# A change to a kernel

A Trainium2 kernel in raw Bass. Each change is traced through the code before it is run; then its result is given, and at the end why.

## The inputs

From the reference program:

~~~python
kernel_name = 'mk_prb_d2_jaxref_r8_2739e7'
~~~

The reference program's inputs, by name, type and shape:

~~~text
L0_attn_hidden_states: float32 [4, 512, 256]
L0_attn_w_qkv: float32 [768, 256]
L0_attn_b_qkv: float32 [768]
L0_attn_w_out: float32 [256, 256]
L0_attn_b_out: float32 [256]
L0_ffn_gate_weight: float32 [16, 256]
L0_ffn_w_gate: float32 [16, 256, 176]
L0_ffn_w_up: float32 [16, 256, 176]
L0_ffn_w_down: float32 [16, 176, 256]
L0_ffn_ws_gate: float32 [256, 352]
L0_ffn_ws_up: float32 [256, 352]
L0_ffn_ws_down: float32 [352, 256]
L1_attn_w_qkv: float32 [384, 256]
L1_attn_b_qkv: float32 [384]
L1_attn_w_out: float32 [256, 256]
L1_attn_b_out: float32 [256]
L1_ffn_W1: float32 [7, 256, 256]
L1_ffn_Wg: float32 [7, 256, 256]
L1_ffn_W2: float32 [7, 256, 256]
L1_ffn_Ws1: float32 [256, 256]
L1_ffn_Wsg: float32 [256, 256]
L1_ffn_Ws2: float32 [256, 256]
L1_ffn_gate_w: float32 [256, 7]
L1_ffn_gate_b: float32 [7]
L1_ffn_biases: float32 [7]
~~~

## The kernel

This version passes the check below. Parts that the changes do not touch are left out, as marked.

~~~python
import concourse.bass as bass
from concourse import mybir
from contextlib import ExitStack
P = 128
B, S, H = 4, 512, 256
T = B * S
TT = T // P
KH = H // P
QT = S // P
E0, TOP0, F0, FS0 = 16, 4, 176, 352
E1, TOP1, F1 = 7, 3, 256
NF0, G0 = 5, 5
NF1, G1 = 4, 4
WC = 2 * KH * P
WT = WC + H
WS = WT + P
NG, R, HD = 8, 4, 8
EPS = 1e-5
LN_COLS = 2 * (E0 + 1)
LN_COLS1 = 2 * (E1 + 1)
AW0 = KH * 3 * H + KH * H + KH * E0
AW1 = KH * (H + 2 * NG * HD) + KH * H + KH * (E1 + 1)
NSELQ = 2 * 4 * P
NSELK = 2 * NG * P
GATE_STEPS = 12
CF = P + 1 + E0 * E0 + E1 * E1 + R
BF = 6 + 3 + 2 * E1 + 2 * H
def program(nc, x_in, aw0_in, aw1_in, sel_in, ffn0_in, ffn1_in, const_in, bias_in, out):
# ... lines 29 to 31 left out
    with ctx:
# ... lines 33 to 40 left out
        wt = sb("wt", [P, T], f32r)
        raw = sb("raw", [P, NF0 * WS])
        awr = sb("awr", [P, max(2 * AW0, 2 * AW1 + NSELQ + NSELK)], f32r)
# ... lines 44 to 53 left out
        work_r = sb("work_r", [P, 13824], f32r)
        work_f = sb("work_f", [P, 7760])
        psum = ctx.enter_context(nc.psum_tensor("psum", [P, 8, 512], f32))
# ... lines 57 to 64 left out
        def carve(tensor):
            at = [0]
# ... lines 67 to 110 left out
        rec = tf(QT * R)
# ... lines 112 to 117 left out
        for nf in (NF0, NF1):
# ... lines 119 to 123 left out
        compared = [[work_f[:, a + i * n:a + (i + 1) * n] for i in range(2)]
# ... lines 125 to 127 left out
        s_raw, s_split, s_wh = sem("s_raw"), sem("s_split"), sem("s_wh")
        s_dve, s_xb, s_ve, s_rt = sem("s_dve"), sem("s_xb"), sem("s_ve"), sem("s_rt")
        s_xn, s_xnT, s_xh, s_xl = sem("s_xn"), sem("s_xnT"), sem("s_xh"), sem("s_xl")
        s_lg, s_ex, s_exd = sem("s_lg"), sem("s_ex"), sem("s_exd")
        s_gw, s_gt, s_wt = sem("s_gw"), sem("s_gt"), sem("s_wt")
        s_lc, s_g0, s_g1 = sem("s_lc"), sem("s_g0"), sem("s_g1")
        a_pj, a_hi, a_lo, a_vt, a_vx = sem("a_pj"), sem("a_hi"), sem("a_lo"), sem("a_vt"), sem("a_vx")
# ... lines 135 to 140 left out
        b_pj, b_kv, b_hi, b_lo, b_vt, b_va = (sem(n) for n in ("b_pj", "b_kv", "b_hi", "b_lo", "b_vt", "b_va"))
        b_sq, b_qs, b_sk, b_ks, b_sn, b_mx = (sem(n) for n in ("b_sq", "b_qs", "b_sk", "b_ks", "b_sn", "b_mx"))
        b_m1, b_m2, b_mt, b_qm, b_st, b_ex = (sem(n) for n in ("b_m1", "b_m2", "b_mt", "b_qm", "b_st", "b_ex"))
        b_km = sem("b_km")
        b_pv, b_ot, b_ox, b_rc, b_on, b_nt = (sem(n) for n in ("b_pv", "b_ot", "b_ox", "b_rc", "b_on", "b_nt"))
        b_nh, b_nl, b_o, b_y = (sem(n) for n in ("b_nh", "b_nl", "b_o", "b_y"))
        block = ctx.enter_context(nc.Block())
        SPLIT_A0 = 1
        SPLIT_F0 = SPLIT_A0
        SPLIT_A1 = SPLIT_F0 + G0 * NF0 + 1
# ... lines 151 to 158 stand in the diff
                sp.dma_start(x[:, b * QT:(b + 1) * QT, :],
                             x_in[b * S:(b + 1) * S, :].rearrange("(t p) h -> p t h", p=P)).then_inc(s_x[b], 16)
            sp.dma_start(const[:], const_in).then_inc(s_c, 16)
            sp.dma_start(bias[:], bias_in).then_inc(s_c, 16)
            sp.dma_start(raw[:, 0:AW0], aw0_in).then_inc(s_raw, 16)
            with sp.Fori(0, G0) as g:
                sp.wait_ge(s_split, g * NF0 + SPLIT_F0)
                sp.dma_start(raw[:], ffn0_in[bass.ts(g, P), :]).then_inc(s_raw, 16)
            sp.wait_ge(s_split, SPLIT_F0 + G0 * NF0)
            sp.dma_start(raw[:, 0:AW1], aw1_in).then_inc(s_raw, 16)
            sp.dma_start(raw[:, AW1:AW1 + NSELQ + NSELK], sel_in).then_inc(s_raw, 16)
            with sp.Fori(0, G1) as g:
                sp.wait_ge(s_split, g * NF1 + SPLIT_F1)
                sp.dma_start(raw[:, 0:NF1 * WS], ffn1_in[bass.ts(g, P), :]).then_inc(s_raw, 16)
            for b in range(B):
                sp.wait_ge(f_y[1], (G1 - 1) * B + b + 2)
# ... lines 175 to 178 left out
        def _(pool):
# ... lines 180 to 190 left out
            def add_bias(layer):
                pool.wait_ge(s_xn, (layer + 1) * TT)
                nc.gpsimd.tensor_tensor(x[:], x[:], bo[layer].unsqueeze(1).broadcast_to([P, TT, H]),
                                        ALU.add).then_inc(s_xb, 1)
            def split_tile(layer, f, wh):
                fw_hi, fw_lo = fw[layer]
                high(fw_hi[:, f, :], raw[:, f * WS:(f + 1) * WS]).then_inc(s_wh, 1)
                pool.wait_ge(s_wh, wh)
                nc.gpsimd.tensor_tensor(fw_lo[:, f, :], raw[:, f * WS:f * WS + WT],
                                        fw_hi[:, f, 0:WT].bitcast(f32), ALU.subtract).then_inc(s_split, 1)
# ... lines 201 to 208 left out
            for g in range(1, G0):
                pool.wait_ge(s_raw, g * 16 + 2 * 16)
                for f in range(NF0):
                    pool.wait_ge(f_dn[0], g * (B * NF0) + (f + 1 - NF0))
                    split_tile(0, f, g * NF0 + (1 + f + 1))
            pool.wait_ge(s_raw, (G0 + 3) * 16)
            high(awr[:, 0:AW1], raw[:, 0:AW1]).then_inc(s_wh, 1)
            pool.wait_ge(s_wh, 1 + G0 * NF0 + 1)
            high(awr[:, 2 * AW1:2 * AW1 + NSELQ + NSELK], raw[:, AW1:AW1 + NSELQ + NSELK])
            nc.gpsimd.tensor_tensor(awr[:, AW1:2 * AW1], raw[:, 0:AW1], awr[:, 0:AW1].bitcast(f32),
                                    ALU.subtract).then_inc(s_split, 1)
            for b in range(B):
                root(1, b)
            def key_copies(b, g):
                pool.wait_ge(b_ks, b * NG + (g + 1))
# ... lines 224 to 234 left out
            pool.wait_ge(s_raw, (G0 + 4) * 16)
# ... lines 236 to 241 left out
            for g in range(1, G1):
                pool.wait_ge(s_raw, g * 16 + (G0 + 4) * 16)
                for f in range(NF1):
                    pool.wait_ge(f_dn[1], g * (B * NF1) + (f + 1 - NF1))
                    split_tile(1, f, g * NF1 + (2 + G0 * NF0 + f + 1))
        @block.tensor
        def _(pe):
# ... lines 249 to 252 left out
            def tokens_t(layer, b):
                pe.wait_ge(s_xn, layer * TT + (b + 1) * QT)
                for k in range(KH):
                    for t in range(QT):
                        ins = nc.tensor.transpose(psum[:, xt_bank(layer, b, k), t * P:(t + 1) * P],
                                                  xn[:, b * QT + t, k * P:(k + 1) * P], ident)
                    ins.then_inc(s_xnT, 1)
            def logits(layer, b, o):
                gate_hi, gate_lo = (w0_hi[2], w0_lo[2]) if layer == 0 else (w1_hi[2], w1_lo[2])
                tok = slice(b * S, (b + 1) * S)
                for k in range(KH):
                    ins = mm3(o, gate_hi[k], gate_lo[k], xt_hi[:, k, tok], xt_lo[:, k, tok], k == 0, k == KH - 1)
                ins.then_inc(s_lg, 1)
# ... lines 266 to 272 left out
            def to_tokens(bank, y_hi, y_lo, w_hi, w_lo, first, last):
                for t in range(QT):
                    tok = slice(t * P, (t + 1) * P)
                    ins = mm3(psum[:, bank + t // 2, (t % 2) * H:(t % 2 + 1) * H], y_hi[:, tok], y_lo[:, tok],
                              w_hi, w_lo, first and t % 2 == 0, last and t % 2 == 1)
                return ins
# ... lines 279 to 288 stand in the diff
                rows = LN_COLS1 if layer else LN_COLS
                def up(j, g, g_off):
                    k, f = j // nf, j % nf
                    pe.wait_ge(s_split, g * nf + (split0 + f + 1 + g_off * nf))
                    if not (isinstance(g, int) and j < 2):
                        pe.wait_ge(h, g * nt + (j - 1 + g_off * nt))
                    tok = slice(k * S, (k + 1) * S)
                    for c in range(2):
                        for i in range(KH):
# ... lines 298 to 303 stand in the diff
                    k, f = j // nf, j % nf
                    pe.wait_ge(lo, g * nt + (j + 1))
                    if f == 0:
                        pe.wait_ge(yf, g * B + (k + 1))
                    to_tokens(6, h_hi[:, j % 4, :], h_lo[:, j % 4, :], fw_hi[:, f, WC:WT], fw_lo[:, f, WC:WT],
                              f == 0, f == nf - 1).then_inc(dn, 1)
                up(0, 0, 0)
                up(1, 0, 0)
                with pe.Fori(0, groups - 1) as g:
# ... lines 313 to 318 left out
                for j in range(nt):
                    if j + 2 < nt:
                        up(j + 2, groups - 1, 0)
# ... lines 322 to 333 left out
            def values_by_key0(b1):
# ... lines 335 to 340 left out
            def attention0(b, last):
                pe.wait_ge(a_lo, b * 4 + 4)
                for t in range(QT):
                    if t == 2:
                        pe.wait_ge(a_y, b + 1)
                    for i in range(KH):
                        q = slice(t * P, (t + 1) * P)
                        ins = mm3(psum[:, t, :], qk_hi[:, i, q], qk_lo[:, i, q], qk_hi[:, 2 + i, :],
                                  qk_lo[:, 2 + i, :], i == 0, i == KH - 1)
                    ins.then_inc(a_sc, 1)
# ... lines 351 to 359 stand in the diff
                if not last:
                    project0(4, 6, b + 1, 2)
# ... lines 362 to 367 left out
                if not last:
# ... lines 369 to 375 left out
            pe.wait_ge(s_split, SPLIT_A0)
            pe.wait_ge(s_xl, 4)
            project0(0, 4, 0, 0)
            tokens_t(0, B - 1)
            for b in range(B):
                if b % 2 == 0:
                    pe.wait_ge(s_xl, 6 + b)
                logits(0, b, psum[:, 4 + b, :])
# ... lines 384 to 388 left out
            pe.wait_ge(a_lo, 4)
            with pe.Fori(0, B - 1) as b:
# ... lines 391 to 399 stand in the diff
                    ins = mm3(o, w1_hi[0][:, i, n * P:(n + 1) * P], w1_lo[0][:, i, n * P:(n + 1) * P],
                              xt_hi[:, i, bass.ts(b1, S)], xt_lo[:, i, bass.ts(b1, S)], i == 0, i == KH - 1)
                ins.then_inc(b_pj, 1)
            def values_by_key(o):
                for t in range(QT):
                    ins = nc.tensor.transpose(o[:, t * P:(t + 1) * P], kv[:, t * P:(t + 1) * P], ident)
                ins.then_inc(b_vt, 1)
            def stack_q(g):
                nc.tensor.matmul(psum[:, 0, :], selq[:, 0, g % 4, :], qc_hi[:, g % NG // 4, :], start=True, stop=False)
                nc.tensor.matmul(psum[:, 0, :], selq[:, 1, g % 4, :], qc_lo[:, g % NG // 4, :],
                                 start=False, stop=True).then_inc(b_sq, 1)
            def stack_k(g):
                nc.tensor.matmul(psum[:, 0, :], selk[0:64, 0, g % NG, :], kc_hi[0:64, :], start=True, stop=False)
                nc.tensor.matmul(psum[:, 0, :], selk[0:64, 1, g % NG, :], kc_lo[0:64, :],
                                 start=False, stop=True).then_inc(b_sk, 1)
            def scores(b, g, i):
                if not (isinstance(b, int) and b * NG + g == 0 and i < 2):
# ... lines 417 to 428 left out
            def values(b, g, t):
# ... lines 430 to 432 left out
                if t == 0 and g == 0:
                    pe.wait_ge(b_va, b + 1)
# ... lines 435 to 449 left out
            TRANSPOSED = (0, 1, 3, 4, 8, 9, 12, 14)
            VALUED = (6, 10)
# ... lines 452 to 457 stand in the diff
                            pe.wait_ge(b_km, b * NG + (s + 1))
                    if front:
# ... lines 460 to 462 left out
                    if back:
                        if i in TRANSPOSED:
# ... lines 465 to 504 stand in the diff
                    maxima_t(b, s)
                if back:
                    values(b, s - 1, QT - 1)
            def sequence(b, last):
# ... lines 509 to 514 stand in the diff
                outputs_t(b, NG - 1)
# ... lines 516 to 551 stand in the diff
                        ins = nc.tensor.transpose(psum[:, 2 * b + k, t * P:(t + 1) * P],
                                                  on[:, b * QT + t, k * P:(k + 1) * P], ident)
                    ins.then_inc(b_nt, 1)
            for b in range(B):
                tok = slice(b * S, (b + 1) * S)
                pe.wait_ge(b_nl, 2 * b + 2)
                for i in range(KH):
# ... lines 559 to 566 stand in the diff
                return nc.scalar.copy(o, i)
            def high_parts(layer, b):
                for k in range(KH):
                    act.wait_ge(s_xnT, layer * 2 * B + b * KH + k + 1)
                    copy(xt_hi[:, k, b * S:(b + 1) * S], psum[:, xt_bank(layer, b, k), :]).then_inc(s_xh, 1)
# ... lines 572 to 576 left out
            def logits(layer, b, o):
                act.wait_ge(s_lg, layer * B + b + 1)
                copy(lt[layer][:, b, :], o).then_inc(s_lt, 1)
            def gating_exp(ne, count, n):
                act.wait_ge(s_ex, count)
                nc.scalar.activation(pr[:, 0:n, 0:ne], pr[:, 0:n, 0:ne], ACT.Exp).then_inc(s_exd, 1)
# ... lines 583 to 589 stand in the diff
                def group(g, norms):
                    for j in range(nt):
                        act.wait_ge(gu, g * nt + (j + 1))
                        nc.scalar.activation(sg[:, j % 2, :], psum[:, j % 2, :], ACT.Silu).then_inc(s, 1)
                        act.wait_ge(h, g * nt + (j + 1))
                        copy(h_hi[:, j % 4, :], hh[:, j % 2, :]).then_inc(hi, 1)
                        if norms and nf < j < nt - nf and j % nf == 3:
                            normalised(1, j // nf - 1)
                with act.Fori(0, groups - 1) as g:
                    group(g, False)
                group(groups - 1, layer == 0)
            for b in range(B):
# ... lines 602 to 608 stand in the diff
                for n in range(4):
                    act.wait_ge(a_pj, b1 * 6 + (n + 1))
                    nc.scalar.activation(qk_hi[:, n, :], psum[:, o0 + n, :], ACT.Identity, bias=bq0[:, n:n + 1]).then_inc(a_hi, 1)
            def values_projected(b1, o0):
                for n in (4, 5):
                    act.wait_ge(a_pj, b1 * 6 + (n + 1))
                    nc.scalar.activation(vt[:, n - 4, :], psum[:, o0 + n - 4, :], ACT.Identity, bias=bq0[:, n:n + 1]).then_inc(a_vt, 1)
            def values_by_key0(b1):
                for c in range(2):
                    act.wait_ge(a_vx, b1 * 2 + (c + 1))
                    copy(v_hi[:, 2 * c:2 * c + 2, :], psum[:, 6 + c, :].rearrange("p (t h) -> p t h", h=H)).then_inc(a_vh, 1)
            def attention0(b, last):
# ... lines 621 to 624 left out
                if not last:
                    projections(b + 1, 4)
                for t in range(QT):
                    act.wait_ge(a_pt, b * QT + (t + 1))
                    copy(p_hi[:, :, t * P:(t + 1) * P], psum[:, 4 + t, :].rearrange("p (c q) -> p c q", q=P)).then_inc(a_ph, 1)
                gating_exp(E0, b + 1, QT)
                if not last:
                    values_projected(b + 1, 2)
                for c in range(KH):
                    act.wait_ge(a_cx, b * 2 + (c + 1))
                    copy(c_hi[:, c, :], psum[:, c, :]).then_inc(a_ch, 1)
                if not last:
# ... lines 637 to 639 left out
            high_parts(0, B - 1)
            for b in range(B):
                logits(0, b, psum[:, 4 + b, :])
            values_projected(0, 4)
            values_by_key0(0)
            with act.Fori(0, B - 1) as b:
                attention0(b, False)
# ... lines 647 to 654 stand in the diff
                    nc.scalar.activation(kv[:], o, ACT.Identity, bias=bq1[:, 2:3]).then_inc(b_kv, 1)
                    nc.scalar.activation(kc_hi[:], o, ACT.Identity, bias=bq1[:, 2:3]).then_inc(b_hi, 1)
            def stack_q(b, g):
                act.wait_ge(b_sq, b * NG + (g + 1))
                copy(qs[g % 2], psum[:, 0, :]).then_inc(b_qs, 1)
            def stack_k(b, g):
                act.wait_ge(b_sk, b * NG + (g + 1))
                if g >= 1:
                    act.wait_ge(b_km, b * NG + g)
                nc.scalar.activation(ks, psum[:, 0, :], ACT.Identity, bias=kone).then_inc(b_ks, 1)
            def stage(b, s, last):
                back, stacks = s >= 1, not (last and s >= NG - 1)
                following = not last and s >= 1
                if last and s == NG:
                    gating_exp(E1, B + 1, TT)
                for t in range(QT):
                    if back:
                        g = s - 1
                        for h in range(2):
                            act.wait_ge(b_st, b * (2 * NG * QT) + ((g * QT + t) * 2 + h + 1))
                            if g * QT + t >= 2:
                                act.wait_ge(b_pv, b * (NG * QT) + (g * QT + t - 1))
                            nc.scalar.activation(pt[t % 2][:, 2 * h:2 * h + 2, :], psum[:, 3 + 2 * h:5 + 2 * h, :],
                                                 ACT.Exp, scale=float(HD) ** -0.5).then_inc(b_ex, 1)
                    if following and s == NG - 1:
                        if t == 0:
                            compact(2, b + 1, psum[:, 0, :])
                        if t == 1:
                            stack_q(b, s + 1)
                        if t == 2:
                            stack_k(b, s + 1)
                    elif stacks:
                        if t == 0:
                            stack_q(b, s + 1)
                        if t == 1:
                            stack_k(b, s + 1)
                        if t == 2 and following and s in (NG - 3, NG - 2):
                            compact(s - (NG - 3), b + 1, psum[:, 0, :])
                if back:
                    act.wait_ge(b_pv, b * (NG * QT) + s * QT)
                    if s >= 2:
                        act.wait_ge(b_ox, b * NG + (s - 1))
                    copy(ot[:], psum[:, 7, :]).then_inc(b_ot, 1)
# ... lines 698 to 715 stand in the diff
            for s in range(1, NG + 1):
                stage(B - 1, s, True)
            gating_weights(1)
            for n in range(2 * B):
                act.wait_ge(b_nt, n + 1)
                b, k = n // KH, n % KH
                copy(on_hi[:, k, b * S:(b + 1) * S], psum[:, n, :]).then_inc(b_nh, 1)
            feed_forward(1, NF1, G1)
        @block.vector
        def _(dve):
# ... lines 726 to 750 left out
            def low_parts(layer, b):
                for k in range(KH):
                    dve.wait_ge(s_xh, layer * 2 * B + b * KH + k + 1)
                    tok = slice(b * S, (b + 1) * S)
                    v.tensor_tensor(xt_lo[:, k, tok], psum[:, xt_bank(layer, b, k), :], xt_hi[:, k, tok].bitcast(f32),
                                    ALU.subtract).then_inc(s_xl, 1)
            def take_logits(layer, ne):
# ... lines 758 to 762 left out
                logits = psum[:, 4:8, :].rearrange("p b (t e) -> p (b t) e", e=P)[:, :, 0:ne]
                if layer == 0:
                    v.tensor_copy(lg[:, :, 0:ne], logits).then_inc(s_lc, 1)
                else:
                    v.tensor_tensor(lg[:, :, 0:ne], logits, gate_b.unsqueeze(1).broadcast_to([P, TT, ne]),
                                    ALU.add).then_inc(s_lc, 1)
                dve.wait_ge(s_lc, layer + 1)
            def gating(layer, ne, top, count, tiles, n, chain, base):
                step = [0]
                assert layer == 1 or n == QT
# ... lines 773 to 776 left out
                ne1 = ne + 1
                l, p, rk = lg[:, tiles, 0:ne], pr[:, 0:n, 0:ne], rank[:, 0:n, 0:ne]
                if layer == 0:
                    l = rank[:, QT:2 * QT, 0:ne]
                sm5, sm6, sm7 = (rs[:, i, 0:n] for i in (5, 6, 7))
                col = lambda c: c.unsqueeze(2).broadcast_to([P, n, ne])
                def exponents():
                    if layer == 0:
# ... lines 785 to 791 stand in the diff
                    then(v.tensor_tensor(p, p, col(sm7), ALU.mult))
                    ca, cb = (c[:, 0:n * ne * ne].rearrange("p (t a b) -> p t a b", a=ne, b=ne) for c in compared[layer])
                    if layer == 1:
                        then(v.tensor_tensor(l, p, route_b.unsqueeze(1).broadcast_to([P, n, ne]), ALU.add))
                    low = (low0, low1)[layer].rearrange("p (a b) -> p a b", b=ne).unsqueeze(1).broadcast_to([P, n, ne, ne])
                    other = l.unsqueeze(2).broadcast_to([P, n, ne, ne])
                    own = l.unsqueeze(3).broadcast_to([P, n, ne, ne])
                    v.tensor_tensor(ca, other, own, ALU.is_gt)
# ... lines 800 to 805 stand in the diff
                    if layer == 1:
                        then(v.reduce_sum(sm6, p, AX.X))
                        then(v.reciprocal(sm7, sm6))
                        then(v.tensor_tensor(p, p, col(sm7), ALU.mult))
                    g = gw[:, 0:TT * 2 * ne1].rearrange("p (t c) -> p t c", c=2 * ne1)[:, tiles, :]
# ... lines 811 to 817 stand in the diff
            def feed_forward(layer, nf, groups):
                gu, s, sp_, h, hi, lo, dn, yf = (q[layer] for q in (f_gu, f_s, f_p, f_h, f_hi, f_lo, f_dn, f_y))
                nt = B * nf
                v.memset(rs[:, 7, 0:1], 0.0).then_inc(yf, 1)
                def add_outputs(g, k):
                    dve.wait_ge(dn, g * nt + (k + 1) * nf)
                    add_to_tokens(slice(k % B * QT, (k % B + 1) * QT), 6).then_inc(yf, 1)
                def group(g, first, norms):
                    for j in range(nt):
                        dve.wait_ge(s, g * nt + (j + 1))
                        v.tensor_tensor(su[:, j % 2, :], sg[:, j % 2, :], psum[:, 2 + j % 2, :], ALU.mult).then_inc(sp_, 1)
                        dve.wait_ge(sp_, g * nt + (j + 1))
                        v.tensor_tensor(hh[:, j % 2, :], su[:, j % 2, :], psum[:, 4 + j % 2, :], ALU.mult).then_inc(h, 1)
                        if j % nf == 1 and (j > nf or not first):
                            add_outputs(g, j // nf - 1)
                        dve.wait_ge(hi, g * nt + (j + 1))
                        v.tensor_tensor(h_lo[:, j % 4, :], hh[:, j % 2, :], h_hi[:, j % 4, :].bitcast(f32),
                                        ALU.subtract).then_inc(lo, 1)
                        if norms and j > nf and j % nf == 2:
                            moments(1, j // nf - 1)
                            root(1, j // nf - 1)
                group(0, True, False)
                with dve.Fori(1, groups - 1) as g:
                    group(g, False, False)
                group(groups - 1, False, layer == 0)
                if layer == 0:
                    low_parts(1, 0)
                add_outputs(groups - 1, B - 1)
# ... lines 846 to 851 stand in the diff
                    dve.wait_ge(a_hi, b1 * 4 + (n + 1))
                    v.scalar_tensor_tensor(out=qk_lo[:, n, :], in0=psum[:, o0 + n, :], scalar=bq0[:, n:n + 1],
                                           in1=qk_hi[:, n, :].bitcast(f32), op0=ALU.add, op1=ALU.subtract).then_inc(a_lo, 1)
            for b in range(B):
                dve.wait_ge(s_x[b], 16)
# ... lines 857 to 870 stand in the diff
            take_logits(0, E0)
            def values_by_key0(b1):
                for c in range(2):
                    dve.wait_ge(a_vh, b1 * 2 + (c + 1))
                    v.tensor_tensor(v_lo[:, 2 * c:2 * c + 2, :], psum[:, 6 + c, :].rearrange("p (t h) -> p t h", h=H),
                                    v_hi[:, 2 * c:2 * c + 2, :].bitcast(f32), ALU.subtract).then_inc(a_vl, 1)
            def attention0(b, last):
# ... lines 878 to 882 left out
                for t in range(QT):
                    dve.wait_ge(a_e, b * QT + (t + 1))
                    v.reciprocal(sm[:, 3, t:t + 1], sm[:, 2, t:t + 1]).then_inc(a_r, 1)
                    dve.wait_ge(a_r, b * QT + (t + 1))
# ... lines 887 to 906 stand in the diff
            values_by_key0(0)
            dve.wait_ge(s_xb, 1)
            with dve.Fori(0, B - 1) as b:
# ... lines 910 to 924 stand in the diff
                else:
                    v.tensor_tensor(kc_lo[:], kv[:], kc_hi[:].bitcast(f32), ALU.subtract).then_inc(b_lo, 1)
            def values_by_key(b1, o):
                dve.wait_ge(b_vt, b1 + 1)
                v.tensor_copy(va[:, :, :, 0:HD], o.rearrange("p (t c) -> p t c", c=P)[:, :, 64:128]
                              .rearrange("p t (g d) -> p t g d", d=HD)).then_inc(b_va, 1)
            def normalise(b, g):
                dve.wait_ge(b_ox, b * NG + (g + 1))
                o = psum[:, 0, :].rearrange("p (q c) -> p q c", c=32)
                v.reciprocal(rec[:].unsqueeze(2), o[:, :, HD:HD + 1]).then_inc(b_rc, 1)
                dve.wait_ge(b_rc, b * NG + (g + 1))
                v.tensor_tensor(on[:, bass.ts(b, QT), g * 32:(g + 1) * 32].rearrange("p t (r d) -> p t r d", d=HD),
                                o[:, :, 0:HD].rearrange("p (t r) d -> p t r d", r=R),
                                rec[:].rearrange("p (t r) -> p t r", r=R).unsqueeze(3).broadcast_to([P, QT, R, HD]),
                                ALU.mult).then_inc(b_on, 1)
# ... lines 940 to 958 stand in the diff
                    if s >= 1:
                        dve.wait_ge(b_mt, b * NG + s)
                    m = mx[:, s % 2, :].unsqueeze(2)
                    z = mz[:].rearrange("p t r c -> p (t r) c")
                    v.tensor_scalar(z[:, :, 24:25], m, -1.0, None, ALU.mult).then_inc(b_m1, 1)
                    dve.wait_ge(b_m1, b * NG + (s + 1))
                    v.scalar_tensor_tensor(out=z[:, :, 25:26], in0=m, scalar=-1.0, in1=z[:, :, 24:25].bitcast(f32),
# ... lines 966 to 979 stand in the diff
                normalise(b, NG - 1)
                values_by_key(b + 1, psum[:, 0, :])
            for s in range(1, NG + 1):
                stage(B - 1, s, True)
            normalise(B - 1, NG - 1)
            for n in range(2 * B):
                dve.wait_ge(b_nh, n + 1)
                b, k = n // KH, n % KH
                v.tensor_tensor(on_lo[:, k, b * S:(b + 1) * S], psum[:, n, :], on_hi[:, k, b * S:(b + 1) * S].bitcast(f32),
                                ALU.subtract).then_inc(b_nl, 1)
            dve.wait_ge(s_xb, 2)
            for b in range(B):
                dve.wait_ge(b_o, b + 1)
                add_to_tokens(slice(b * QT, (b + 1) * QT), 2 * b).then_inc(b_y, 1)
            feed_forward(1, NF1, G1)
# ... lines 995 to 1068 left out
~~~

## The check

Each version is built for the chip and then run in the instruction-level simulator with its race detector on. The run must end, and the outputs must be finite and agree with the reference within bounds. A version can fail by a data race, a semaphore race, a deadlock, NaN or inf, wrong values, a read of memory that it has not written, or a refusal by the build. The simulator fills memory that was never written with NaN and refuses most reads of bytes that still belong to an earlier tile.

## Change 1, to the kernel above

~~~diff
--- before.py
+++ after.py
@@ -151,8 +151,10 @@
         SPLIT_F1 = SPLIT_A1
         def xt_bank(layer, b, k):
             return 2 * k + b if layer == 1 and b < 2 else 2 * b + k
-        def outputs_at(s, following):
-            return 13 if following and s in (NG - 3, NG - 2, NG - 1) else 10
+        def turns(s, following):
+            if following and s == NG - 1:
+                return {"project": 2, "stack_q": 5, "stack_k": 9, "outputs": 12}
+            return {"stack_q": 2, "stack_k": 5, "outputs": 9, "project": 11}
         @block.sync
         def _(sp):
             for b in range(B):
@@ -279,10 +281,10 @@
             def gating_transposes(layer, cols):
                 pe.wait_ge(s_gw, B + layer)
                 for t in range(TT):
-                    ins = nc.tensor.transpose(psum[:, 4 + t // 4, (t % 4) * P:(t % 4 + 1) * P],
+                    ins = nc.tensor.transpose(psum[:, 4 - layer + t // 4, (t % 4) * P:(t % 4 + 1) * P],
                                               gw[:, t * cols:t * cols + P].bitcast(f32), ident)
                 ins.then_inc(s_gt, 1)
-            def feed_forward(layer, nf, groups, split0):
+            def feed_forward(layer, nf, groups, split0, free):
                 gu, h, lo, dn, yf = (s[layer] for s in (f_gu, f_h, f_lo, f_dn, f_y))
                 fw_hi, fw_lo = fw[layer]
                 nt = B * nf
@@ -298,6 +300,9 @@
                             col = (c * KH + i) * P
                             mm3(psum[:, 2 * c + j % 2, :], fw_hi[:, f, col:col + P], fw_lo[:, f, col:col + P],
                                 xt_hi[:, i, tok], xt_lo[:, i, tok], i == 0, i == KH - 1)
+                    if isinstance(g, int) and j == 0:
+                        pe.wait_ge(s_wt, layer + 1)
+                        free()
                     nc.tensor.matmul(psum[:, 4 + j % 2, :], fw_hi[0:rows, f, WT:WS], wt[0:rows, tok],
                                      start=True, stop=True).then_inc(gu, 1)
                 def down(j, g):
@@ -351,9 +356,10 @@
                 pe.wait_ge(a_vl, b * 2 + 2)
                 if not last:
                     project0(0, 4, b + 1, 4)
-                    pe.wait_ge(a_lo, b * 4 + 8)
                 for t in range(QT):
                     pe.wait_ge(a_p, b * QT + (t + 1))
+                    if not last:
+                        pe.wait_ge(a_lo, b * 4 + (5 + t))
                     for c in range(QT):
                         ins = nc.tensor.transpose(psum[:, 4 + t, c * P:(c + 1) * P], prob[:, t, c * P:(c + 1) * P], ident)
                     ins.then_inc(a_pt, 1)
@@ -391,9 +397,8 @@
                 attention0(b, False)
             attention0(B - 1, True)
             gating_transposes(0, LN_COLS)
-            pe.wait_ge(s_wt, 1)
             pe.wait_ge(a_y, B + 1)
-            feed_forward(0, NF0, G0, SPLIT_F0)
+            feed_forward(0, NF0, G0, SPLIT_F0, lambda: None)
             NP, NQ = NG * QT * R, NG * QT
             def project(n, b1, o):
                 for i in range(KH):
@@ -452,6 +457,7 @@
             def stage(b, s, last):
                 front, back, stacks = not (last and s == NG), s >= 1, not (last and s >= NG - 1)
                 following = not last and s >= 1
+                turn = turns(s, following)
                 for i in range(QT * R):
                     if i == 0:
                         if front:
@@ -465,40 +471,39 @@
                             scores_t(b, s - 1, TRANSPOSED.index(i))
                         if i in VALUED:
                             values(b, s - 1, VALUED.index(i))
-                    if i == 2:
-                        if s == 1:
-                            pe.wait_ge(b_on, b * NG + 1)
-                        if following and s == NG - 1:
-                            project(2, b + 1, psum[:, 0, :])
-                        elif stacks:
-                            if s == 0:
-                                pe.wait_ge(b_ks, 1)
-                            stack_q(s + 1)
-                    if i == 7:
-                        if following and s == NG - 1:
+                    projects = following and s >= NG - 3
+                    if i == 2 and s == 1:
+                        pe.wait_ge(b_on, b * NG + 1)
+                    if i == turn["project"] and projects:
+                        if s < NG - 1:
+                            pe.wait_ge(b_on, b * NG + s)
+                        project((s - (NG - 3)) % 3, b + 1, psum[:, 0, :])
+                    if i == turn["stack_q"] and stacks:
+                        if s == 0:
+                            pe.wait_ge(b_ks, 1)
+                            pe.wait_ge(b_qs, 1)
+                        if projects and s == NG - 1:
                             pe.wait_ge(b_hi, b * 3 + 6)
-                            stack_q(s + 1)
-                        elif stacks:
-                            pe.wait_ge(b_qs, b * NG + (s + 2))
-                            stack_k(s + 1)
-                    if i == 11:
-                        if following and s == NG - 1:
-                            pe.wait_ge(b_qs, b * NG + (s + 2))
+                        stack_q(s + 1)
+                    if i == turn["stack_k"] and stacks:
+                        pe.wait_ge(b_qs, b * NG + (s + 2))
+                        if projects and s == NG - 1:
                             pe.wait_ge(b_lo, b * 3 + 6)
-                            stack_k(s + 1)
-                        elif following and s in (NG - 3, NG - 2):
-                            pe.wait_ge(b_ks, b * NG + (s + 2))
-                            project(s - (NG - 3), b + 1, psum[:, 0, :])
-                    if i == outputs_at(s, following) and s >= 2:
-                        if following and s in (NG - 3, NG - 2):
-                            pe.wait_ge(b_lo, b * 3 + (s - (NG - 3) + 4))
-                        elif stacks:
+                        stack_k(s + 1)
+                    if i == turn["outputs"] and s >= 2:
+                        if stacks:
                             pe.wait_ge(b_ks, b * NG + (s + 2))
                         outputs_t(b, s - 2)
+                    if s == 0 and i in (3, 6, 9, 12):
+                        n = (3, 6, 9, 12).index(i)
+                        pe.wait_ge(s_xl, 2 * B + (6 if n < 2 else 8))
+                        logits(1, n, psum[:, 4 + n, :])
                 if back:
                     values(b, s - 1, 2)
                 if front:
-                    if s >= 2:
+                    if following and s in (NG - 3, NG - 2):
+                        pe.wait_ge(b_lo, b * 3 + (s - (NG - 3) + 4))
+                    elif s >= 2:
                         pe.wait_ge(b_on, b * NG + s)
                     else:
                         pe.wait_ge(b_ks, b * NG + (s + 2))
@@ -509,6 +514,7 @@
                 for s in range(1, NG + 1):
                     stage(b, s, last)
                 if last:
+                    gating_transposes(1, LN_COLS1)
                     pe.wait_ge(b_on, b * NG + NG)
                 else:
                     pe.wait_ge(b_qm, b * NG + (NG + 1))
@@ -516,36 +522,31 @@
                 if not last:
                     pe.wait_ge(b_on, b * NG + (NG + 1))
                     values_by_key(psum[:, 0, :])
-            for b in range(1, B - 1):
-                tokens_t(1, b)
+            tokens_t(1, 1)
+            tokens_t(1, 2)
             pe.wait_ge(s_split, SPLIT_A1)
+            pe.wait_ge(s_xl, 2 * B + 2)
+            project(2, 0, psum[:, 0, :])
+            project(0, 0, psum[:, 2, :])
             pe.wait_ge(s_xl, 2 * B + 4)
-            for n in range(3):
-                project(n, 0, psum[:, 1 + n, :])
-            tokens_t(1, B - 1)
-            pe.wait_ge(s_xl, 2 * B + 6)
-            logits(1, 0, psum[:, 4, :])
+            project(1, 0, psum[:, 1, :])
+            pe.wait_ge(b_lo, 1)
+            stack_k(0)
+            pe.wait_ge(b_kv, 1)
+            values_by_key(psum[:, 3, :])
+            pe.wait_ge(b_ks, 1)
             pe.wait_ge(b_lo, 3)
             stack_q(0)
-            logits(1, 1, psum[:, 5, :])
-            pe.wait_ge(b_qs, 1)
-            stack_k(0)
-            pe.wait_ge(b_kv, 1)
-            values_by_key(psum[:, 1, :])
-            pe.wait_ge(s_xl, 2 * B + 8)
-            logits(1, 2, psum[:, 6, :])
-            logits(1, 3, psum[:, 7, :])
+            tokens_t(1, B - 1)
+            stage(0, 0, False)
             logits_by_token(1)
-            pe.wait_ge(b_va, 1)
-            stage(0, 0, False)
             pe.wait_ge(s_lc, 2)
             with pe.Fori(0, B - 1) as b:
                 sequence(b, False)
             sequence(B - 1, True)
-            gating_transposes(1, LN_COLS1)
             pe.wait_ge(b_on, B * NG + 1)
             for b in range(B):
-                if b == 2:
+                if b == 1:
                     pe.wait_ge(s_wt, 2)
                 for k in range(KH):
                     for t in range(QT):
@@ -559,8 +560,8 @@
                     ins = to_tokens(2 * b, on_hi[:, i, tok], on_lo[:, i, tok], w1_hi[1][:, i, :], w1_lo[1][:, i, :],
                                     i == 0, i == KH - 1)
                 ins.then_inc(b_o, 1)
-            pe.wait_ge(b_y, B)
-            feed_forward(1, NF1, G1, SPLIT_F1)
+            pe.wait_ge(b_y, 2)
+            feed_forward(1, NF1, G1, SPLIT_F1, lambda: pe.wait_ge(b_y, B))
         @block.scalar
         def _(act):
             def copy(o, i):
@@ -583,7 +584,7 @@
             def gating_weights(layer):
                 act.wait_ge(s_gt, layer + 1)
                 rows = LN_COLS1 if layer else LN_COLS
-                copy(wt[0:rows, :].rearrange("p (a b) -> p a b", a=B), psum[0:rows, 4:8, :]).then_inc(s_wt, 1)
+                copy(wt[0:rows, :].rearrange("p (a b) -> p a b", a=B), psum[0:rows, 4 - layer:8 - layer, :]).then_inc(s_wt, 1)
             def feed_forward(layer, nf, groups):
                 gu, s, h, hi = (q[layer] for q in (f_gu, f_s, f_h, f_hi))
                 nt = B * nf
@@ -602,7 +603,7 @@
                 normalised(0, b)
                 if b >= 1:
                     high_parts(0, b - 1)
-                if b == 1:
+                if b == 2:
                     act.wait_ge(s_raw, 16)
                     copy(awr[:, 0:AW0], raw[:, 0:AW0]).then_inc(s_wh, 1)
             def projections(b1, o0):
@@ -647,8 +648,8 @@
             attention0(B - 1, True)
             gating_weights(0)
             feed_forward(0, NF0, G0)
-            def compact(n, b1, o):
-                act.wait_ge(b_pj, b1 * 3 + (n + 1))
+            def compact(n, b1, o, at=None):
+                act.wait_ge(b_pj, b1 * 3 + ((n if at is None else at) + 1))
                 if n < 2:
                     nc.scalar.activation(qc_hi[:, n, :], o, ACT.Identity, bias=bq1[:, n:n + 1]).then_inc(b_hi, 1)
                 else:
@@ -698,18 +699,19 @@
             high_parts(1, 0)
             normalised(1, B - 2)
             high_parts(1, 1)
+            compact(2, 0, psum[:, 0, :], 0)
+            compact(0, 0, psum[:, 2, :], 1)
+            high_parts(1, 2)
             normalised(1, B - 1)
-            high_parts(1, 2)
-            for n in range(3):
-                compact(n, 0, psum[:, 1 + n, :])
+            stack_k(0, 0)
+            compact(1, 0, psum[:, 1, :], 2)
+            stack_q(0, 0)
             high_parts(1, 3)
+            stack_q(0, 1)
             logits(1, 0, psum[:, 4, :])
-            stack_q(0, 0)
-            logits(1, 1, psum[:, 5, :])
-            stack_k(0, 0)
-            logits(1, 2, psum[:, 6, :])
-            logits(1, 3, psum[:, 7, :])
-            stage(0, 0, False)
+            stack_k(0, 1)
+            for b in range(1, B):
+                logits(1, b, psum[:, 4 + b, :])
             with act.Fori(0, B - 1) as b:
                 for s in range(1, NG + 1):
                     stage(b, s, False)
@@ -785,7 +787,7 @@
                         then(v.tensor_copy(l, lg[:, tiles, 0:ne]))
                     then(v.reduce_max(sm5, l, AX.X))
                     v.tensor_tensor(p, l, col(sm5), ALU.subtract).then_inc(s_ex, 1)
-                def weights():
+                def comparisons():
                     dve.wait_ge(s_exd, count)
                     then(v.reduce_sum(sm6, p, AX.X))
                     then(v.reciprocal(sm7, sm6))
@@ -800,6 +802,8 @@
                     then(v.tensor_tensor(cb, other, own, ALU.is_equal))
                     then(v.tensor_tensor(cb, cb, low, ALU.mult))
                     then(v.tensor_tensor(ca, ca, cb, ALU.add))
+                def weights():
+                    ca = compared[layer][0][:, 0:n * ne * ne].rearrange("p (t a b) -> p t a b", a=ne, b=ne)
                     then(v.tensor_reduce(rk, ca, AX.X, ALU.add))
                     then(v.tensor_scalar(rk, rk, float(top), None, ALU.is_lt))
                     then(v.tensor_tensor(p, p, rk, ALU.mult))
@@ -811,7 +815,7 @@
                     then(v.tensor_scalar(g[:, :, 0:ne], p, 1.0, None, ALU.mult))
                     v.tensor_tensor(g[:, :, ne1:ne1 + ne], p, g[:, :, 0:ne].bitcast(f32), ALU.subtract).then_inc(s_gw, 1)
                     return step[0]
-                return exponents, weights
+                return exponents, comparisons, weights
             def add_to_tokens(tiles, bank):
                 return v.tensor_tensor(x[:, tiles, :], x[:, tiles, :],
                                        psum[:, bank:bank + 2, :].rearrange("p c (t h) -> p (c t) h", h=H), ALU.add)
@@ -846,6 +850,7 @@
                 if layer == 0:
                     dve.wait_ge(yf, groups * B + 1)
                     moments(1, B - 1)
+                    low_parts(1, 1)
                     root(1, B - 1)
             def projections(b1, o0):
                 for n in range(4):
@@ -857,14 +862,13 @@
                 moments(0, b)
                 if b >= 1:
                     root(0, b - 1)
-                if b >= 2:
-                    low_parts(0, b - 2)
-                if b == 2:
-                    dve.wait_ge(s_wh, 1)
-                    v.tensor_tensor(awr[:, AW0:2 * AW0], raw[:, 0:AW0], awr[:, 0:AW0].bitcast(f32),
-                                    ALU.subtract).then_inc(s_split, 1)
+            low_parts(0, 0)
             root(0, B - 1)
-            low_parts(0, B - 2)
+            low_parts(0, 1)
+            dve.wait_ge(s_wh, 1)
+            v.tensor_tensor(awr[:, AW0:2 * AW0], raw[:, 0:AW0], awr[:, 0:AW0].bitcast(f32),
+                            ALU.subtract).then_inc(s_split, 1)
+            low_parts(0, 2)
             dve.wait_ge(s_c, 32)
             projections(0, 0)
             low_parts(0, B - 1)
@@ -887,20 +891,21 @@
                     v.tensor_scalar(prob[:, t, :], prob[:, t, :], sm[:, 3, t:t + 1], None, ALU.mult).then_inc(a_p, 1)
                 if not last:
                     projections(b + 1, 4)
-                exponents, weights = gating(0, E0, TOP0, b + 1, bass.ts(b, QT), QT, s_g0, b * GATE_STEPS)
+                exponents, comparisons, weights = gating(0, E0, TOP0, b + 1, bass.ts(b, QT), QT, s_g0, b * GATE_STEPS)
                 exponents()
                 for t in range(QT):
                     dve.wait_ge(a_ph, b * QT + (t + 1))
                     q = slice(t * P, (t + 1) * P)
                     v.tensor_tensor(p_lo[:, :, q], psum[:, 4 + t, :].rearrange("p (c q) -> p c q", q=P),
                                     p_hi[:, :, q].bitcast(f32), ALU.subtract).then_inc(a_pl, 1)
-                steps = weights()
-                assert steps == GATE_STEPS, steps
+                comparisons()
                 for c in range(KH):
                     dve.wait_ge(a_ch, b * 2 + (c + 1))
                     v.tensor_tensor(c_lo[:, c, :], psum[:, c, :], c_hi[:, c, :].bitcast(f32), ALU.subtract).then_inc(a_cl, 1)
                 if not last:
                     values_by_key0(b + 1)
+                steps = weights()
+                assert steps == GATE_STEPS, steps
                 dve.wait_ge(a_o, b + 1)
                 add_to_tokens(bass.ts(b, QT), 2).then_inc(a_y, 1)
             v.memset(sm[:, 3, 0:1], 0.0).then_inc(a_y, 1)
@@ -910,15 +915,13 @@
                 attention0(b, False)
             attention0(B - 1, True)
             feed_forward(0, NF0, G0)
-            for b in range(1, B - 1):
-                low_parts(1, b)
             def clear():
                 then(v.memset(va[:], 0.0))
                 v.memset(va[:, :, :, HD:HD + 1], 1.0)
                 then(v.memset(mz[:].bitcast(mybir.dt.uint32), 0))
             NP = NG * QT * R
-            def compact(n, b1, o):
-                dve.wait_ge(b_hi, b1 * 3 + (n + 1))
+            def compact(n, b1, o, at=None):
+                dve.wait_ge(b_hi, b1 * 3 + ((n if at is None else at) + 1))
                 if n < 2:
                     v.scalar_tensor_tensor(out=qc_lo[:, n, :], in0=o, scalar=bq1[:, n:n + 1],
                                            in1=qc_hi[:, n, :].bitcast(f32), op0=ALU.add, op1=ALU.subtract).then_inc(b_lo, 1)
@@ -940,19 +943,20 @@
             def stage(b, s, last):
                 front, following = not (last and s == NG), not last and s >= 1
                 if not front:
-                    exponents, weights = gating(1, E1, TOP1, B + 1, slice(0, TT), TT, s_g1, 0)
+                    exponents, comparisons, weights = gating(1, E1, TOP1, B + 1, slice(0, TT), TT, s_g1, 0)
                     exponents()
+                    comparisons()
                     weights()
-                out_at = outputs_at(s, following) + 1
+                turn = turns(s, following)
                 for i in range(QT * R):
                     if front:
                         dve.wait_ge(b_sn, b * NP + (s * QT * R + i + 1))
                         v.reduce_max(mx[:, s % 2, i:i + 1], psum[:, 1 + i % 2, :], AX.X).then_inc(b_mx, 1)
-                    if following and i == 4 and s == NG - 1:
+                    if following and i == turn["project"] + 2 and s == NG - 1:
                         compact(2, b + 1, psum[:, 0, :])
-                    if following and i == 12 and s in (NG - 3, NG - 2):
+                    if following and i == turn["project"] + 2 and s in (NG - 3, NG - 2):
                         compact(s - (NG - 3), b + 1, psum[:, 0, :])
-                    if i == out_at and s >= 2:
+                    if i == turn["outputs"] + 1 and s >= 2:
                         normalise(b, s - 2)
                 if front:
                     dve.wait_ge(b_mx, b * NP + (s + 1) * QT * R)
@@ -966,14 +970,16 @@
                                            op0=ALU.mult, op1=ALU.subtract).then_inc(b_m2, 1)
                     dve.wait_ge(b_mt, b * NG + (s + 1))
                     v.tensor_tensor(qm[s % 2], psum[:, 0, :], qs[s % 2].bitcast(f32), ALU.add).then_inc(b_qm, 1)
-            for n in range(3):
-                compact(n, 0, psum[:, 1 + n, :])
+            compact(2, 0, psum[:, 0, :], 0)
+            compact(0, 0, psum[:, 2, :], 1)
+            clear()
+            compact(1, 0, psum[:, 1, :], 2)
+            v.memset(rec[:], 0.0).then_inc(b_on, 1)
+            values_by_key(0, psum[:, 3, :])
+            low_parts(1, B - 2)
             low_parts(1, B - 1)
-            v.memset(rec[:], 0.0).then_inc(b_on, 1)
-            clear()
-            values_by_key(0, psum[:, 1, :])
+            stage(0, 0, False)
             take_logits(1, E1)
-            stage(0, 0, False)
             with dve.Fori(0, B - 1) as b:
                 for s in range(1, NG + 1):
                     stage(b, s, False)
~~~

### Trace

1. The hunks, in order.
 - `turns` replaces `outputs_at`: loop positions for `project`, `stack_q`, `stack_k` and `outputs`.
 - `gating_transposes`: layer 1 moves to banks 3..6. PE `feed_forward` gains `free` and waits on `s_wt` inside `up`.
 - `attention0` on PE: the `a_lo` wait becomes one per t, banks 4..7.
 - Layer 0 call: `s_wt` wait moved.
 - PE `stage`: bank 0 users are rescheduled; layer 1 `logits` go into stage (0,0), banks 4..7; the tail waits change.
 - `sequence` and PE prologue: gating transposes earlier, new projection order, banks 0..3.
 - PE ending: `s_wt` at b == 1, and `b_y` 2, then B.
 - ACT: `gating_weights` banks, the `awr` copy at b == 2, `compact` with `at`, prologue order.
 - DVE: `comparisons` split from `weights`, `low_parts` moved, `compact` with `at`, `compact` and `normalise` positions from `turns`, prologue order.

2. Layer 0 start. ACT copies `awr` at b == 2 and increments `s_wh`. DVE waits `s_wh` 1 after `low_parts(0, 1)`. ACT `high_parts(0, 1)` follows `normalised(0, 2)`, whose `root(0, 2)` DVE issues in its b = 3 trip, before `low_parts(0, 0)`. No cycle shows.

3. `attention0`. Could a transpose overwrite a projection still being read in bank 4+t? `projections(b + 1, 4)` on DVE reads bank 4+n and posts `a_lo` b*4+5+n. PE waits b*4+(5+t) before bank 4+t, and the DVE increment follows ACT's `a_hi`. Closed by that wait. The comparison result `ca` is rebuilt in `weights` over the same slice of `compared[layer][0]`, and no printed line between writes it.

4. `feed_forward` with `free`. For layer 1, `up(0,0,0)` writes banks 0 and 2, which batches 0 and 1 used (`2 * b`, two banks each). `b_y` 2 frees banks 0..3. The bank 4 matmul comes after `free()`, which waits `b_y` B. `up(1,0,0)` follows on the same queue. `isinstance(g, int) and j == 0` holds once only, since the last group's calls start at j = 2. Layer 0 waits `s_wt` 1 before bank 4 and before reading `wt`. Closed.

5. Layer 1 gating transposes, banks 3..6. ACT reads these as `psum[:, 3 + 2 * h:5 + 2 * h, :]`. It posts the last `b_pv`-related copies only after its exponentials. The lines of `values` that wait on `b_ex` are left out, so this is not settled here. The copy reads `4 - layer:8 - layer`, matching. The attention transposes of b = 0 use banks 0, 1; b = 1 reaches bank 3 after `s_wt` 2.

6. Layer 1 prologue. `s_xl` 10 frees banks 0 and 2; `project(2)` and `project(0)` write them. `s_xl` 12 frees 1 and 3. `b_pj` is 1, 2, 3 for projections 2, 0, 1; ACT waits 1, 2, 3 through `at`, and DVE waits `b_hi` 1, 2, 3. `b_lo` 1 means `kc_lo` exists, so `stack_k(0)` may run in bank 0. `values_by_key` in bank 3 is copied by DVE before `take_logits`, whose `s_lc` 2 PE awaits before stage 1. DVE `low_parts(1, 1)` precedes `root(1, B - 1)`, and ACT's `high_parts(1, 1)` does not need that root. No cycle shows.

7. Does anything order `qs[0]` before the first scores? The old `pe.wait_ge(b_qs, 1)` before `stack_k(0)` is gone. The new one sits at i == 2 in stage (0,0), after scores 0 and 1. `b_km` 1 follows `b_ks` 1, which ACT posts before `stack_q(0, 0)`. The operands and possible waits of `scores` are in left-out lines, so this stays a suspicion.

8. Logits in stage (0,0): i = 3 and 6 wait `s_xl` 14 for banks 4, 5 (batch 2's tokens); i = 9 and 12 wait 16 for banks 6, 7. Closed. DVE issues both `low_parts` before its `stage(0, 0, False)`.

9. Stages with projection, b = 0, not last. `projects = following and s >= NG - 3` with NG = 8 is true for s = 5, 6, 7 and also 8, because `sequence` runs `range(1, NG + 1)`.
 - s = 5: `outputs_t(0, 3)` at i = 9 and `normalise(0, 3)` at DVE i = 10 gives `b_on` 5 (the memset gave 1). PE waits `b_on` 5 at i = 11, then `project(0)`. The tail waits `b_lo` 4. Sound.
 - s = 6: `b_on` 6, `project(1)`, tail `b_lo` 5. Sound.
 - s = 7: `turns` gives project 2, stack_q 5, stack_k 9, outputs 12. `project(2)` at i = 2; `stack_q` waits `b_hi` 6, `stack_k` waits `b_lo` 6. ACT's t = 0, 1, 2 order agrees.

10. s = 8: `turns(8, True)` returns the ordinary table, with project at 11. The removed code projected only at 5, 6 and 7. The new condition `i == turn["project"] and projects` is met at i = 11. `(8 - 5) % 3` is 0, so the call is `project(0, 1, psum[:, 0, :])`, a fourth projection. `if s < NG - 1` is false, so the `b_on` wait is skipped.

11. Is bank 0 free there by another route? PE at i = 9 waits `b_ks` 10 and issues `outputs_t(0, 6)`. DVE reads it in `normalise(b, s - 2)` at i = 10, after the `reduce_max` of i = 10: a reciprocal of bank 0, then the multiply reading bank 0, then `b_on` 8. PE's score 11 reuses the bank of score 9, so the maximum it needs is that of i = 9, which DVE issues before `normalise`. Nothing printed makes PE await `b_on` 8 until the stage tail (`elif s >= 2: pe.wait_ge(b_on, b * NG + s)`), after the projection. Even a wait on the i = 10 maximum would come before `normalise` in DVE order. PE's matmul writes bank 0 while DVE may be reading it. The Trainium skill's PSUM page says TensorE and VectorE on one bank × quadrant must be kept apart by semaphore, and hardware does not arbitrate.

12. Further effects. `b_pj` rises by 4 per trip where ACT's `compact` expects 3. After b = 0 it is 7, so the b = 1, s = 5 wait for 2*3+1 = 7 is already met and ACT may read bank 0 before the real projection. That is a later fault of the same origin.

13. Ranking. The earliest suspicion is `qs[0]` in stage (0,0), depending on hidden lines; it would also be a data race. The printed lines establish the unordered bank 0 write at b = 0, s = 8, i = 11 against `normalise(0, 6)`, with every wait able to pass up to that point. The miscounted `b_pj` comes afterwards. The forecast is a data race on PSUM bank 0.

Verdict before the run: it fails with a data race (chance of passing: 4 in 100).

### Result

The version failed with a data race.

~~~text
RaceCondition: Single-core race (core 0)
READ(work_r) without proper synchronization with prior op WRITE(work_r) which is Activation instruction #334, but this READ is only synchronized with Activation instructions through #333.
Prior Instruction I-5723 : ACT TensorCopy wait:S[b_sq]>=1 out=[dt.float32r@work_r_set+3072:[[13824, 128], [1, 512]]] in=[dt.float32@psum_set:[[4096, 128], [1, 512]]]  update:S[b_qs]++1
Current Instruction I-2132 :  PE Matmult wait:S[b_km]>=1 out=[dt.float32@psum_set+512:[[4096, 128], [1, 512]]] in=[dt.float32r@work_r_set+5120:[[13824, 128], [1, 512]], dt.float32r@work_r_set+3072:[[13824, 128], [1, 128]]] start_tensor_calc=True stop_tensor_calc=True tile_size=(128, 128) tile_position=(0, 0)  update:S[b_sn]++1
~~~

## Trying a fix

Step 7 found it: ACT #334, the `b_sq` copy updating `b_qs`, writes `qs[0]` at offset 3072; PE reads that at `b_km` 1 without having waited for `b_qs` 1. The `b_qs` 1 wait must precede `scores`. The patch also ends the extra projection of step 10, bounding `projects` at NG.

~~~diff
--- before.py
+++ after.py
@@ -472,5 +472,5 @@
                         if i in VALUED:
                             values(b, s - 1, VALUED.index(i))
-                    projects = following and s >= NG - 3
+                    projects = following and NG - 3 <= s < NG
                     if i == 2 and s == 1:
                         pe.wait_ge(b_on, b * NG + 1)
@@ -482,5 +482,4 @@
                         if s == 0:
                             pe.wait_ge(b_ks, 1)
-                            pe.wait_ge(b_qs, 1)
                         if projects and s == NG - 1:
                             pe.wait_ge(b_hi, b * 3 + 6)
@@ -539,4 +538,5 @@
             stack_q(0)
             tokens_t(1, B - 1)
+            pe.wait_ge(b_qs, 1)
             stage(0, 0, False)
             logits_by_token(1)
~~~

Every score of stage (0,0) now follows the `qs[0]` copy, and the wait still covers bank 0 before `stack_q(1)`. ACT posts `b_qs` 1 before `high_parts(1, 3)`, so no cycle appears. Projections return to three per trip, matching `b_pj`, `b_hi` and `b_lo`. The main remaining risk is the layer 1 gating transposes in banks 3 to 6, which likely rest on a `b_ex` wait in left-out lines of `values`. Chance of passing: 80 in 100.

The patched version passed the check.

The run confirms that the patched version passes the check; it was not run on a chip. The patch cures the fault: the `b_qs` 1 wait now stands before the first score, which needs `qs[0]`. The `projects` bound was not run alone, so its need is not proven by a run. The forecast's `b_ex` wait was a guess at left-out lines.

## Why change 1 failed

The kernel before the change had `pe.wait_ge(b_qs, 1)` between `stack_q(0)` and `stack_k(0)`, before the stage. PE did not hold `b_km` 1 alone: of its waits before the first score, `b_lo` 3 reaches furthest along ACT's queue. It orders PE after ACT's `compact(1, ...)` but not after the copy that follows it. The deciding rule, from the Trainium skill's overview, is that engines synchronize only through semaphores. The message reports that no wait covers this pair, so a chip could read a `qs[0]` that is stale or partly written.

The trace in hindsight. The trace ranked the wrong cause first. Step 7 held the reported pair, with the right wait removed and the right late wait found, but left it a suspicion because the body of `scores` is left out. The result settles it.

Step 13 is false in "a data race on PSUM bank 0": the reported race is on `work_r`, at stage (0, 0).

Steps 10 to 12 describe a second fault that recounts correctly: s = 8 gives `(8 - 5) % 3` = 0, and `b_pj` reaches 3 + 4 = 7. The failing run stopped before it, so no run showed it; the patched version lacks it through `NG - 3 <= s < NG`. Step 5 rested on left-out lines; the patched version passed with those banks unchanged.

To carry over. When a change reorders producers or moves a wait on one, check that some wait before the first consumer orders it after each product, on the product's own semaphore or through one that follows it. A wait at a later turn of the consuming loop comes too late.
